# A change to a kernel

A Trainium2 kernel in raw Bass for eight cores. Each change is traced through the code before it is run; then its result is given, and at the end why.

## The inputs

From the reference program:

~~~python
kernel_name = 'mk_seq_postln_d1_jaxref_r8_698a29'
_drawn_inputs = setup_inputs
def setup_inputs(seed: int=0):
    np.random.seed(seed)
    _w = jnp.asarray
    def _L0_attn_setup():
        import jax, jax.numpy as jnp
        import numpy as np
        B, L = (4, 256)
        D_MODEL, D_INNER, D_STATE, DT_RANK, D_CONV = (128, 256, 16, 64, 4)
        key = jax.random.key(seed)
        ks = jax.random.split(key, 10)
        s = lambda k, shape, sc: jax.random.normal(k, shape, dtype=jnp.float32) * sc
        return {'x': s(ks[0], (B, L, D_MODEL), 1.0), 'W_in': s(ks[1], (2 * D_INNER, D_MODEL), D_MODEL ** (-0.5)), 'conv_w': s(ks[2], (D_INNER, D_CONV), D_CONV ** (-0.5)), 'conv_b': s(ks[3], (D_INNER,), 0.02), 'A_log': jnp.log(jnp.arange(1, D_STATE + 1, dtype=jnp.float32)), 'D': jnp.ones((D_INNER,), dtype=jnp.float32), 'W_x': s(ks[4], (DT_RANK + 2 * D_STATE, D_INNER), D_INNER ** (-0.5)), 'W_dt': s(ks[5], (D_INNER, DT_RANK), DT_RANK ** (-0.5)), 'b_dt': s(ks[6], (D_INNER,), 0.02) - 4.0, 'W_out': s(ks[7], (D_MODEL, D_INNER), D_INNER ** (-0.5))}
    _L0_attn_in = _L0_attn_setup()
    def _L0_ffn_setup():
        import jax, jax.numpy as jnp
        import numpy as np
        E = 8
        K = 2
        D = 128
        P = 512
        key = jax.random.key(seed)
        ks = jax.random.split(key, 8)
        s = lambda fan_in: 1.0 / np.sqrt(fan_in)
        x = jax.random.normal(ks[0], (2, 256, D), dtype=jnp.float32)
        W1 = jax.random.normal(ks[1], (E, D, P), dtype=jnp.float32) * s(D)
        b1 = jax.random.normal(ks[2], (E, P), dtype=jnp.float32) * 0.01
        W2 = jax.random.normal(ks[3], (E, P, D), dtype=jnp.float32) * s(P)
        b2 = jax.random.normal(ks[4], (E, D), dtype=jnp.float32) * 0.01
        Wr = jax.random.normal(ks[5], (D, E), dtype=jnp.float32) * s(D)
        br = jax.random.normal(ks[6], (E,), dtype=jnp.float32) * 0.01
        return {'x': x, 'W1': W1, 'b1': b1, 'W2': W2, 'b2': b2, 'Wr': Wr, 'br': br}
    _L0_ffn_in = _L0_ffn_setup()
    _d = {'L0_attn_x': _L0_attn_in['x'], 'L0_attn_W_in': _L0_attn_in['W_in'], 'L0_attn_conv_w': _L0_attn_in['conv_w'], 'L0_attn_conv_b': _L0_attn_in['conv_b'], 'L0_attn_A_log': _L0_attn_in['A_log'], 'L0_attn_D': _L0_attn_in['D'], 'L0_attn_W_x': _L0_attn_in['W_x'], 'L0_attn_W_dt': _L0_attn_in['W_dt'], 'L0_attn_b_dt': _L0_attn_in['b_dt'], 'L0_attn_W_out': _L0_attn_in['W_out'], 'L0_ffn_W1': _L0_ffn_in['W1'], 'L0_ffn_b1': _L0_ffn_in['b1'], 'L0_ffn_W2': _L0_ffn_in['W2'], 'L0_ffn_b2': _L0_ffn_in['b2'], 'L0_ffn_Wr': _L0_ffn_in['Wr'], 'L0_ffn_br': _L0_ffn_in['br']}
    _x0 = _d['L0_attn_x']
    _d['L0_attn_x'] = jax.random.normal(jax.random.fold_in(jax.random.key(seed), 1), (4, 1024, 128), dtype=_x0.dtype)
    del _x0
    return _d
def setup_inputs(seed=0):
    import zlib
    import numpy as np
    out = dict(_drawn_inputs(seed))
    spreads = {'L0_attn_D': (1.0, 0.2)}
    factors = {'L0_attn_b_dt': 64.0,
     'L0_ffn_b1': 8.0,
     'L0_ffn_b2': 8.0,
     'L0_attn_W_x': 8.0,
     'L0_attn_W_dt': 8.0,
     'L0_attn_A_log': 8.0}
    for name, (base, spread) in spreads.items():
        noise = np.random.default_rng([zlib.crc32(name.encode()), seed]).standard_normal(out[name].shape)
        drawn = base * np.exp(spread * noise) if base else spread * noise
        out[name] = jnp.asarray(drawn.astype(out[name].dtype))
    for name, factor in factors.items():
        out[name] = (out[name] * factor).astype(out[name].dtype)
    return out
~~~

## The kernel

This version passes the check below. Parts that the changes do not touch are left out, as marked.

~~~python
from contextlib import ExitStack
import numpy as np
import concourse.bass as bass
from concourse import mybir
F32 = mybir.dt.float32
F32R = mybir.dt.float32r
ALU = mybir.AluOpType
ACT = mybir.ActivationFunctionType
AX_X = mybir.AxisListType.X
CORES = 8
P = 128
EPS = 1e-5
def mamba_moe_half(nc, xt, w_in_in, mats_in, wdt_in, vec_in, b2_in, w1_in, w2_in, out):
    DM, HALF = xt.shape[1:]
    TOKENS = 2 * HALF
    DI = wdt_in.shape[1]
    DH = DI // P
    RK = wdt_in.shape[0] - 1
    NS = (P - RK) // 4
    NE, PF = 2 * w1_in.shape[0], w1_in.shape[3]
    NC = PF // P
    TILES = HALF // P
    CHUNKS = 2
    TC = HALF // CHUNKS
    NT = TC // P
# ... lines 26 to 30 left out
    for name, width in widths:
        at[name] = slice(col, col + width)
        col += width
    NV = col
    NP = NS // 2
    PAIRS = CHUNKS * NP
    EF_RING, ABAR_RING, RING = 5, 6, 2
    Q = P // 2
    DG = DI // Q
    PAIR = DG * TC
    EXPERTS_HELD = 4
    HIDDEN = EXPERTS_HELD * NC
    FFN_AHEAD = 3
# ... lines 44 to 51 left out
    def sem(name):
        return ctx.enter_context(nc.semaphore(name))
    with ctx:
        mats = sb("mats", [P, 2 * DH + 2, P])
        wx, wout, ident, later_t = mats[:, 0:DH], mats[:, DH:2 * DH], mats[:, 2 * DH], mats[:, 2 * DH + 1]
# ... lines 57 to 65 left out
        a_exp, a_neg = sb("a_exp", [P, NS + NP]), sb("a_neg", [P, NS + NP])
# ... lines 67 to 73 left out
        gate = sb("gate", [P, DH, HALF])
# ... lines 75 to 78 left out
        h = [sb(f"h{i}", [P, DG, TC]) for i in range(RING)]
        hc = [sb(f"hc{i}", [P, DG, TC]) for i in range(RING)]
        carry = [sb(f"carry{c}", [P, NP, DG]) for c in range(CHUNKS)]
        h0_rows = [sb(f"h0_rows{i}", [P, DI]) for i in range(2)]
        gated_y = sb("gated_y", [P, DH, TC])
        x1 = sb("x1", [P, TILES, DM])
        w2_lo_late = sb("w2_lo_late", [P, NE // 2, NC, DM], F32R)
        x1t_hi, x1t_lo = ([sb(f"{n}{c}", [P, TC], F32R) for c in range(CHUNKS)] for n in ("x1t_hi", "x1t_lo"))
# ... lines 87 to 94 left out
        route_rows, b2_rows = sb("route_rows", [NE, TC]), sb("b2_rows", [NE, DM])
        weight = sb("weight", [P, NE, TC])
        weighted = [sb(f"weighted{i}", [P, TC]) for i in range(2)]
        total = [sb(f"total{i}", [P, TC]) for i in range(2)]
        w2 = sb("w2", [P, NE, NC, DM], scope=before_ctx)
        hidden = sb("hidden", [P, HIDDEN, TC], scope=before_ctx)
# ... lines 101 to 105 left out
        hidden_lo_ring = sb("hidden_lo", [P, HIDDEN, TC], F32R)
# ... lines 107 to 114 left out
        h_flat, hc_flat = (ring[1][:].rearrange("p g t -> p (g t)") for ring in (h, hc))
# ... lines 116 to 119 left out
        abar_of = [by_group(abar[:, n % ABAR_RING]) for n in range(PAIRS - 1)] + [by_group(ef_room[-1][:])]
        dt_after = h[0][:].rearrange("p g t -> p (g t)")[:, 0:2 * DI].rearrange("p (c d) -> p c d", c=2)
        b_warm_rows = gated_y[RK:RK + NS].rearrange("p i t -> p (i t)")
# ... lines 123 to 127 left out
        hidden_hi = hidden_hi_room[:, 0:EXPERTS_HELD, 0:NC * TC].rearrange("p e (c t) -> p e c t", c=NC)
        hidden_lo = hidden_lo_ring[:].rearrange("p (e c) t -> p e c t", c=NC)
        AB, C = ps("AB", [P, 2048]), ps("C", [P, 1024])
        A, B = AB[:, 0:1024], AB[:, 1024:2048]
# ... lines 132 to 139 left out
        b_rows, c_rows, drive = banks[0][:, 0:TC], banks[0][:, TC:2 * TC], by_group(B)
        h0_turn_bank = [banks[i][:, DI:DI + DG] for i in (7, 1)]
        h0_rows_bank = [banks[i][:, 0:DI] for i in (7, 1)]
        ysum_bank = banks[6]
# ... lines 144 to 146 left out
        attn_bank = [(banks[7], banks[0])[c][:, 0:TC] for c in range(CHUNKS)]
        x1t_bank = [(banks[1], banks[0])[c][:, 0:TC] for c in range(CHUNKS)]
        score_bank = [(banks[7], banks[0])[c][:, TC:TC + NT * NE] for c in range(CHUNKS)]
        route_bank = [(banks[1], banks[0])[c][0:NE, 0:TC] for c in range(CHUNKS)]
        sum_bank = banks[0][:, 0:TC]
        bias_bank = banks[1][:, TC:2 * TC]
        route_dram = nc.dram_tensor("route_scratch", (NE, TC), F32, kind="Internal").ap()
        w_xr_loaded, w_z_loaded = sem("w_xr_loaded"), sem("w_z_loaded")
        xw_loaded, xm_loaded, vec_loaded = sem("xw_loaded"), sem("xm_loaded"), sem("vec_loaded")
        mats_loaded, wdt_loaded, w1_loaded = sem("mats_loaded"), sem("wdt_loaded"), [sem(f"w1_loaded{i}") for i in range(4)]
        w2_loaded, b2_loaded = sem("w2_loaded"), sem("b2_loaded")
        dt_crossed, u_crossed = ([sem(f"{n}_crossed{c}") for c in range(CHUNKS)] for n in ("dt", "u"))
        dt_own, u_own, dt_own_moved = sem("dt_own"), [sem(f"u_own{c}") for c in range(CHUNKS)], sem("dt_own_moved")
        warmup_set, dve_set, pool_set, wr_split, select_set, picks_set, d_diag_ready, h0_cleared = (
            sem("warmup_set"), sem("dve_set"), sem("pool_set"), sem("wr_split"), sem("select_set"), sem("picks_set"),
            sem("d_diag_ready"), sem("h0_cleared"))
        xr_ready, conv_begun, conv_step = sem("xr_ready"), sem("conv_begun"), sem("conv_step")
        tapped_ready, pool_conv_step, last_ready, last_tapped = (
            sem("tapped_ready"), sem("pool_conv_step"), sem("last_ready"), sem("last_tapped"))
        xs_ready, z_ready, gate_ready = sem("xs_ready"), sem("z_ready"), sem("gate_ready")
        xdbl_w_ready, b_warm_ready, warm_copied, b_rows_copied = (
            sem("xdbl_w_ready"), sem("b_warm_ready"), sem("warm_copied"), sem("b_rows_copied"))
        xdbl_m_ready, main_copied, bc_ready = sem("xdbl_m_ready"), sem("main_copied"), sem("bc_ready")
        v_w_ready, v_m_ready, xst_ready = sem("v_w_ready"), sem("v_m_ready"), sem("xst_ready")
        late_summed, bc_rounded = sem("late_summed"), sem("bc_rounded")
        dt_w_ready, dt_m_ready, u_w_ready = sem("dt_w_ready"), sem("dt_m_ready"), sem("u_w_ready")
        a_exp_ready, a_ready, later_ready = sem("a_exp_ready"), sem("a_ready"), sem("later_ready")
        e_ready, f_dve, f_pool, h0_turned = sem("e_ready"), sem("f_dve"), sem("f_pool"), sem("h0_turned")
# ... lines 175 to 180 stand in the diff
        ln1_step, ln1_pow, ln1_done = sem("ln1_step"), sem("ln1_pow"), sem("ln1_done")
        ln2_step, ln2_pow, ln2_done = sem("ln2_step"), sem("ln2_pow"), sem("ln2_done")
        x1t_ready, x1t_hi_done, x1t_lo_done = sem("x1t_ready"), sem("x1t_hi_done"), sem("x1t_lo_done")
        score_ready, router_step, router_exp, route_turned, route_copied = (
            sem("score_ready"), sem("router_step"), sem("router_exp"), sem("route_turned"), sem("route_copied"))
        route_stored = sem("route_stored")
        weight_loaded = [sem(f"weight_loaded{i}") for i in range(4)]
        w1_hi_done, w1_split = sem("w1_hi_done"), sem("w1_split")
        w2_hi_done, w2_split = [sem(f"w2_hi_done{k}") for k in range(NE // 2)], [sem(f"w2_split{k}") for k in range(NE // 2)]
        hidden_hi_act, hidden_hi_dve, hidden_split = sem("hidden_hi_act"), sem("hidden_hi_dve"), sem("hidden_split")
        w1_ready, gelu_done, y_ready, y_taken, ffn_added = (
            sem("w1_ready"), sem("gelu_done"), sem("y_ready"), sem("y_taken"), sem("ffn_added"))
        bias_ready, bias_taken, term_weighed = sem("bias_ready"), sem("bias_taken"), sem("term_weighed")
        sum_ready, out_stored = sem("sum_ready"), sem("out_stored")
        def half_of(ring, e, j):
            return ring[:, e % EXPERTS_HELD, j * NC // 2:(j + 1) * NC // 2]
        def late_half(e, j):
            return wide_late[(2 * e + j) % 4].rearrange("p (c t) -> p c t", c=NC // 2)
        def hidden_room_free(engine, e):
            engine.wait_ge(scan_done, PAIRS)
            engine.wait_ge(y_ready, NE + e - EXPERTS_HELD + 1)
        TERMS = NE + 1
        def tokens(c):
            return slice(c * TC, (c + 1) * TC)
        def tiles(c):
            return slice(c * NT, (c + 1) * NT)
        LATE, EARLY = slice(TILES // 2, TILES), slice(0, TILES // 2)
# ... lines 208 to 214 left out
        def half_of_channels(j):
            return slice(j * Q, (j + 1) * Q)
        def over_groups(rows):
            return rows.unsqueeze(1).to_broadcast([P, DG, TC])
        block = ctx.enter_context(nc.Block())
        @block.sync
        def _(sp):
# ... lines 222 to 228 left out
            def cross_dt(c):
                sp.wait_ge(dt_m_ready, c + 1)
                for j in range(2):
                    sp.dma_start(dt_both[half_of_channels(1 - j), j::2, tokens(c)],
                                 dt_m[half_of_channels(j), :, tokens(c)]).then_inc(dt_crossed[c], 16)
            def cross_u(c):
                for j in range(2):
                    sp.wait_ge(u_own[c], j + 1)
                    sp.dma_start(u_both[half_of_channels(1 - j), j::2, tokens(c)],
                                 u_both[half_of_channels(j), j::2, tokens(c)]).then_inc(u_crossed[c], 16)
# ... lines 239 to 241 left out
            for j in range(2):
                sp.dma_start(dt_both[half_of_channels(j), j::2, tokens(1)],
                             dt_m[half_of_channels(j), :, tokens(1)]).then_inc(dt_own_moved, 16)
# ... lines 245 to 248 left out
            sp.wait_ge(route_copied, CHUNKS)
# ... lines 250 to 255 left out
            sp.dma_start(out[0:TC].rearrange("(t p) c -> p t c", p=P), x1[:, tiles(0), :]).then_inc(out_stored, 16)
            sp.wait_ge(ln2_done, CHUNKS)
            sp.dma_start(out[(CHUNKS - 1) * TC:].rearrange("(t p) c -> p t c", p=P),
                         x1[:, tiles(CHUNKS - 1), :]).then_inc(out_stored, 16)
            sp.wait_ge(out_stored, 16 * CHUNKS)
        @block.gpsimd
        def _(pool):
# ... lines 263 to 268 left out
            def over_partitions(rows):
                return rows.unsqueeze(2).to_broadcast([P, 2 * NS, Q])
            def rest_of_w1(k):
                two = slice(2 * k, 2 * k + 2)
                pool.wait_ge(w1_hi_done, k + 1)
                pool.tensor_tensor(w1_lo[:, two], w1_raw[:, two], w1_hi[:, two].bitcast(F32), ALU.subtract).then_inc(w1_split, 1)
            def decay_rates():
                pool.wait_ge(vec_loaded, 16)
                pool.wait_ge(pool_set, 4)
                pool.tensor_tensor(a_exp[:], euler[:, 0:1].to_broadcast([P, NS + NP]), alog, ALU.pow).then_inc(a_exp_ready, 1)
                pool.wait_ge(a_exp_ready, 1)
                pool.tensor_scalar(a_neg[:], a_exp[:], -1.0, None, ALU.mult).then_inc(a_ready, 1)
            def conv_by_pool():
                i = channels_of(BY_POOL)
                pool.wait_ge(last_ready, 1)
                for back in range(1, TAPS):
                    pool.tensor_scalar(tapped[:, back - 1, 0:back], last_kept[:, TAPS - 1 - back:], conv_w[:, i, TAPS - 1 - back:TAPS - back],
                                       None, ALU.mult).then_inc(last_tapped, 1)
                pool.wait_ge(last_tapped, TAPS - 1)
                pool.wait_ge(conv_begun, BY_POOL + 1)
                for back in range(1, TAPS):
# ... lines 290 to 292 left out
                    pool.tensor_tensor(xs_m[:, i], xs_m[:, i], tapped[:, back - 1], ALU.add).then_inc(pool_conv_step, 1)
            def own_dt():
                pool.wait_ge(u_own[0], 2)
                for j in range(2):
                    p = half_of_channels(j)
                    pool.tensor_copy(dt_both[p, j::2, tokens(0)], dt_m[p, :, tokens(0)]).then_inc(dt_own, 1)
            def own_u():
                pool.wait_ge(dt_m_ready, 2)
                pool.wait_ge(xs_ready, 2 * DH)
                for j in range(2):
                    p = half_of_channels(j)
                    pool.tensor_tensor(u_both[p, j::2, tokens(1)], dt_m[p, :, tokens(1)], xs_m[p, :, tokens(1)],
                                       ALU.mult).then_inc(u_own[1], 1)
            def d_row(i):
                pool.tensor_scalar(d_diag[:, i, :], ident, d_skip[:, i:i + 1], None, ALU.mult).then_inc(d_diag_ready, 1)
# ... lines 308 to 310 left out
            pool.tensor_tensor(select[:], over_partitions(ident[:, RK:RK + 2 * NS]), over_partitions(ident[:, RK + 2 * NS:P]),
                               ALU.add).then_inc(select_set, 1)
# ... lines 313 to 319 left out
            for s in range(BY_DVE, NS):
                pool.wait_ge(e_ready, s + BY_DVE + 1)
                pool.tensor_tensor(ef[s % EF_RING][:], ef[s % EF_RING][:], u_w[:], ALU.mult).then_inc(f_pool, 1)
            def power(step, value, done, v, r):
                pool.wait_ge(step, value)
                pool.tensor_tensor(r[:], v[:], minus_half[:], ALU.pow).then_inc(done, 1)
            def route_exp(c):
                pool.wait_ge(router_step, ROUTER_STEPS * c + 3)
                pool.tensor_tensor(e_below[:], euler[:], below[:], ALU.pow).then_inc(router_exp, 1)
            def add_term(m):
                pool.wait_ge(term_weighed, m + 1)
                if m == 0:
                    pool.tensor_tensor(total[0][:], x1[:, tiles(0), :].rearrange("p t d -> p (t d)"), weighted[0][:],
                                       ALU.add).then_inc(ffn_added, 1)
# ... lines 334 to 343 stand in the diff
                if 2 * k < NE // 2:
                    pool.wait_ge(y_ready, 2 * k + 2)
                pool.tensor_tensor(w2_lo[k], w2[:, 2 * k:2 * k + 2], w2_hi[k].bitcast(F32), ALU.subtract).then_inc(w2_split[k], 1)
            LN = 2 * NT + 1
            rest_of_w1(0)
            rest_of_w1(1)
            rest_of_w1(2)
            rest_of_w1(3)
            power(ln1_step, LN, ln1_pow, vareps, rstd)
            rest_of_w2(2)
            route_exp(0)
            pool.wait_ge(router_step, ROUTER_STEPS)
            rest_of_w2(3)
            add_term(0)
            add_term(1)
            add_term(2)
            rest_of_w2(0)
            add_term(3)
            add_term(4)
            rest_of_w2(1)
            add_term(5)
            add_term(6)
            power(ln1_step, 2 * LN, ln1_pow, vareps, rstd)
# ... lines 367 to 376 stand in the diff
        def _(act):
            act.dma_start(vec[:], vec_in).then_inc(vec_loaded, 16)
            act.preload_act_table(ACT.Silu)
            def conv_begin(k):
                dst = xs_w if k < DH else xs_m[:]
                i = channels_of(k)
                act.wait_ge(xr_ready, k + 1)
                act.activation(dst[:, i, :], xr_bank[k], ACT.Identity, bias=conv_b[:, i:i + 1],
                               scale=conv_w[:, i, TAPS - 1:TAPS]).then_inc(conv_begun, 1)
            def silu_x(k):
# ... lines 387 to 401 left out
            def gate_z(i):
                act.wait_ge(z_ready, i + 1)
                act.activation(gate[:, i, :], z_bank[i], ACT.Silu).then_inc(gate_ready, 1)
# ... lines 405 to 423 left out
            for k, half in enumerate((LATE, EARLY)):
                act.wait_ge(v_w_ready, k + 1)
                act.activation(dt_w[:, half], vw_bank[:, half], ACT.Softplus).then_inc(dt_w_ready, 1)
            for c in range(CHUNKS):
                act.wait_ge(v_m_ready, c + 1)
                act.activation(dt_m[:, :, tokens(c)], vm_bank[c], ACT.Softplus).then_inc(dt_m_ready, 1)
# ... lines 430 to 434 left out
            def decay(n):
                c, k = divmod(n, NP)
                act.wait_ge(dt_crossed[c], 16 * 2)
                act.wait_ge(*((dt_own, 2) if c == 0 else (dt_own_moved, 16 * 2)))
                if n == PAIRS - 1:
# ... lines 440 to 442 left out
                act.activation(abar_of[n], dt_both[:, :, tokens(c)], ACT.Exp,
# ... lines 444 to 449 left out
            def carry_out(k):
                act.wait_ge(scan_done, k + 1)
                act.copy(carry[1][:, k, :], h[k % RING][:, :, TC - 1]).then_inc(carried, 1)
# ... lines 453 to 456 left out
            for s in range(BY_DVE):
                for k, half in enumerate((LATE, EARLY)):
# ... lines 459 to 464 left out
            for k in range(NP):
# ... lines 466 to 480 left out
            for n in range(NP + 1, PAIRS - 2):
                decay(n)
                if n == NP + 1:
                    carry_out(NP - 1)
            decay(PAIRS - 2)
            decay(PAIRS - 1)
# ... lines 487 to 490 left out
            def x1_hi(c):
                act.wait_ge(x1t_ready, c + 1)
                act.copy(x1t_hi[c][:], x1t_bank[c]).then_inc(x1t_hi_done, 1)
# ... lines 494 to 496 left out
            def weigh_term(m):
                if m == 1:
                    act.wait_ge(bias_ready, 1)
                    act.copy(weighted[1][:], bias_bank).then_inc(term_weighed, 1)
# ... lines 501 to 504 left out
                if m > 1:
                    act.wait_ge(ffn_added, m - 1)
                for t in range(NT):
                    w = slice(t * P, (t + 1) * P)
                    ins = act.activation(weighted[m % 2][:, w], y_of[e][:, w], ACT.Copy, scale=route[:, t, e:e + 1])
                ins.then_inc(term_weighed, 1)
            def gelus(c):
                for pair in range(NE * NC // 2):
# ... lines 513 to 522 left out
                    if E < EXPERTS_HELD:
                        act.wait_ge(w1_split, E + 1)
                    if c == 0 and E * NC >= HIDDEN:
                        act.wait_ge(y_ready, E - EXPERTS_HELD + 1)
                    for i in range(2):
                        before = wide[G % 2][:, i * TC:(i + 1) * TC] if c == 0 else late_half(e, j)[:, i]
# ... lines 529 to 545 left out
        def _(dve):
# ... lines 547 to 550 left out
            def conv_taps(k):
# ... lines 552 to 557 left out
                for back in range(1, TAPS):
# ... lines 559 to 561 left out
                    kept = slice(back, HALF) if k < DH else slice(0, HALF)
                    behind = xr_bank[k][:, 0:HALF - back] if k < DH else xr_back(i, back)
                    ins = dve.scalar_tensor_tensor(out=dst[:, i, kept], in0=behind, scalar=tap, in1=dst[:, i, kept],
                                                   op0=ALU.mult, op1=ALU.add)
# ... lines 566 to 573 left out
            dve.tensor_tensor(fold[:], ident[:, 0:Q], ident[:, Q:P], ALU.add).then_inc(picks_set, 1)
            dve.tensor_reduce(turn_pick[:], ident.rearrange("p (t r) -> p r t", t=TILES)[:, 0:2, :], AX_X, ALU.add).then_inc(picks_set, 1)
            def u_of_warm(k, half):
                dve.wait_ge(dt_w_ready, k + 1)
                dve.tensor_tensor(u_w[:, half], xst_bank[:, half], dt_w[:, half], ALU.mult).then_inc(u_w_ready, 1)
            lo = slice(RK + 2 * NS, P)
# ... lines 580 to 585 left out
            dve.tensor_tensor(dt_after[:, 1], dt_w[:, TILES - 2], dt_w[:, TILES - 1], ALU.add).then_inc(late_summed, 1)
# ... lines 587 to 595 left out
            dve.tensor_tensor(dt_after[:, 0], dt_after[:, 1], dt_w[:, 1], ALU.add).then_inc(late_summed, 1)
            dve.wait_ge(dt_m_ready, 1)
            dve.wait_ge(xs_ready, 2 * DH)
            for j in range(2):
                p = half_of_channels(j)
                dve.tensor_tensor(u_both[p, j::2, tokens(0)], dt_m[p, :, tokens(0)], xs_m[p, :, tokens(0)],
                                  ALU.mult).then_inc(u_own[0], 1)
# ... lines 603 to 609 left out
            for s in range(BY_DVE):
                for k, half in enumerate((LATE, EARLY)):
                    dve.wait_ge(e_ready, 2 * s + k + 1)
                    dve.tensor_tensor(ef[s][:, half], warm_decay[k], u_w[:, half], ALU.mult).then_inc(f_dve, 1)
            def drive_in(n):
                c = n // NP
# ... lines 616 to 619 left out
                dve.tensor_tensor(drive, u_both[:, :, tokens(c)], over_groups(b_rows), ALU.mult).then_inc(drive_done, 1)
            def scan(n):
                c, k = divmod(n, NP)
                dve.wait_ge(drive_done, n + 1)
                dve.wait_ge(abar_ready, n + 1)
                if n == 1:
                    dve.wait_ge(dt_crossed[1], 16 * 2)
                    dve.wait_ge(dt_own_moved, 16 * 2)
                    dve.wait_ge(u_own[1], 2)
                dve.wait_ge(*((carry_ready, k + 1) if c == 0 else (carried, k + 1)))
                if n >= RING:
# ... lines 631 to 636 stand in the diff
            def times_c(n):
                dve.wait_ge(scan_done, n + 1)
                dve.wait_ge(c_ready, n + 1)
# ... lines 640 to 653 stand in the diff
                    dve.bn_stats(st[:, i, :], bank[:, i * P:(i + 1) * P]).then_inc(step, 1)
                dve.wait_ge(step, first + NT)
                for i in range(NT):
                    dve.bn_aggr(mv[:, i, :], st[:, i, :]).then_inc(step, 1)
                dve.wait_ge(step, first + 2 * NT)
                dve.tensor_scalar(ve[:], mv[:, :, 1], EPS, None, ALU.add).then_inc(step, 1)
            def normalise(c, bank, powered, mv, r, done):
                dve.wait_ge(powered, c + 1)
                for i in range(NT):
                    ins = dve.tensor_scalar(x1[:, c * NT + i, :], bank[:, i * P:(i + 1) * P], mv[:, i, 0:1], r[:, i:i + 1],
                                            ALU.subtract, ALU.mult)
                ins.then_inc(done, 1)
            def x1_lo(c):
                dve.wait_ge(x1t_hi_done, c + 1)
                dve.tensor_tensor(x1t_lo[c][:], x1t_bank[c], x1t_hi[c][:].bitcast(F32), ALU.subtract).then_inc(x1t_lo_done, 1)
            def over_experts(column):
                return column.unsqueeze(2).to_broadcast([P, NT, NE])
            def router(c):
# ... lines 672 to 674 left out
                dve.tensor_tensor(score[:], score_bank[c].rearrange("p (t e) -> p t e", t=NT),
                                  br.unsqueeze(1).to_broadcast([P, NT, NE]), ALU.add).then_inc(router_step, 1)
# ... lines 677 to 689 left out
                dve.tensor_tensor_scan(rank[:].rearrange("p t e -> p (t e)"), not_first[:].rearrange("p t e -> p (t e)"),
                                       equal[:].rearrange("p t e -> p (t e)"), 0.0, ALU.mult,
                                       ALU.add).then_inc(router_step, 1)
                dve.tensor_reduce(n_above[:], above[:], AX_X, ALU.add).then_inc(router_step, 1)
                step(8)
                dve.tensor_scalar(room[:], n_above[:], -1.0, 2.0, ALU.mult, ALU.add).then_inc(router_step, 1)
# ... lines 696 to 698 left out
                dve.tensor_tensor(rank[:], rank[:], equal[:], ALU.mult).then_inc(router_step, 1)
                step(11)
                dve.tensor_tensor(chosen[:], rank[:], above[:], ALU.add).then_inc(router_step, 1)
# ... lines 702 to 704 left out
                dve.tensor_tensor(emask[:], escore[:], chosen[:], ALU.mult).then_inc(router_step, 1)
                step(14)
                dve.tensor_reduce(esum[:], emask[:], AX_X, ALU.add).then_inc(router_step, 1)
                step(15)
                dve.reciprocal(einv[:], esum[:]).then_inc(router_step, 1)
                step(16)
                if c > 0:
                    dve.wait_ge(route_turned, c)
                    dve.wait_ge(term_weighed, TERMS)
                dve.tensor_tensor(route[:], emask[:], over_experts(einv[:]), ALU.mult).then_inc(router_step, 1)
            def weigh(e):
# ... lines 716 to 722 stand in the diff
                hidden_room_free(dve, e)
                dve.wait_ge(hidden_hi_act, e + 1)
                dve.tensor_tensor(half_of(hidden_lo, e, 0), late_half(e, 0), half_of(hidden_hi, e, 0).bitcast(F32),
                                  ALU.subtract).then_inc(hidden_split, 1)
                dve.wait_ge(gelu_done, (NE + e) * NC // 2 + 2)
                dve.tensor_copy(half_of(hidden_hi, e, 1), late_half(e, 1)).then_inc(hidden_hi_dve, 1)
                dve.wait_ge(hidden_hi_dve, e + 1)
                dve.tensor_tensor(half_of(hidden_lo, e, 1), late_half(e, 1), half_of(hidden_hi, e, 1).bitcast(F32),
                                  ALU.subtract).then_inc(hidden_split, 1)
            normed2 = (total[0][:], sum_bank)
            def norm2_begin(c):
                dve.wait_ge(*((ffn_added, TERMS), (sum_ready, 1))[c])
                statistics(c, normed2[c], stats2, meanvar2, vareps2, ln2_step)
            def norm2_end(c):
                normalise(c, normed2[c], ln2_pow, meanvar2, rstd2, ln2_done)
            def norm1_begin(c):
                dve.wait_ge(attn_ready, c + 1)
                statistics(c, attn_bank[c], stats, meanvar, vareps, ln1_step)
            def norm1_end(c):
                normalise(c, attn_bank[c], ln1_pow, meanvar, rstd, ln1_done)
            for n in range(NP):
                drive_in(n)
# ... lines 745 to 751 stand in the diff
            norm1_end(0)
            drive_in(9)
            x1_lo(0)
            scan(9)
            times_c(9)
            router(0)
            drive_in(10)
            scan(10)
            times_c(10)
            for n in range(11, PAIRS):
                drive_in(n)
                scan(n)
                times_c(n)
            gate_y(1)
            norm1_begin(1)
# ... lines 767 to 778 stand in the diff
                    norm2_end(0)
            norm2_begin(1)
            norm2_end(1)
        @block.tensor
        def _(pe):
            pe.wait_ge(warmup_set, 1)
            for _ in range(3):
                pe.matmul(banks[7], warmup[:, 0:P], warmup[:, 0:512], start=True, stop=True)
            pe.wait_ge(w_xr_loaded, 16)
            pe.wait_ge(xw_loaded, 16)
            for k in range(2 * DH):
# ... lines 790 to 812 left out
            for t in range(TILES):
                for i in range(DH):
                    ins = pe.transpose(xst_bank[:, t, i * P:(i + 1) * P], xs_w[:, i, t * P:(t + 1) * P], ident)
# ... lines 816 to 828 left out
            for t in range(TILES):
                ins = pe.matmul(bw_bank[:, t, :], b_warm_rows[:, t * P:(t + 1) * P], ident[RK:RK + NS, RK:RK + NS], start=True, stop=True)
# ... lines 831 to 833 left out
            for c in range(CHUNKS):
                for i in range(DH):
                    ins = pe.matmul(vm_bank[c][:, i, :], wdt[:, i * P:(i + 1) * P], dt_rank_m[:, tokens(c)], start=True, stop=True)
# ... lines 837 to 840 left out
            pe.wait_ge(dt_w_ready, 2)
            pe.matmul(later_bank[:, EARLY, :], later_t, dt_w[:, EARLY, :], start=True, stop=False)
            pe.wait_ge(late_summed, 2)
            pe.matmul(later_bank[:, EARLY, :], ones[:], dt_after, start=False, stop=True).then_inc(later_ready, 1)
            def skip_in(c):
                if c == 0:
                    pe.wait_ge(bc_ready, 1)
                    pe.wait_ge(d_diag_ready, DH)
                else:
                    pe.wait_ge(gated, c)
                for i in range(DH):
# ... lines 852 to 860 stand in the diff
            def spread(bank, row, n, ready):
                c = n // NP
                pe.matmul(bank, select[RK:P, row:row + 2].rearrange("p r q -> p (r q)"),
                          bc_parts[RK:P, tokens(c)], start=True, stop=True).then_inc(ready, 1)
            def rows_of_b(n):
                if n == 0:
                    pe.wait_ge(select_set, 1)
                    pe.wait_ge(u_w_ready, 2)
                else:
                    pe.wait_ge(drive_done, n)
                spread(b_rows, 2 * (n % NP), n, b_ready)
            def rows_of_c(n):
                pe.wait_ge(drive_done, n + 1)
                if n > 0:
                    pe.wait_ge(hc_done, n)
                spread(c_rows, NS + 2 * (n % NP), n, c_ready)
            def rows_for(n):
                rows_of_c(n)
                if n + 1 < PAIRS:
# ... lines 880 to 891 left out
                                    ef[s % EF_RING][:, t, :], start=(j == 0), stop=(j == 1))
                ins.then_inc(ef_read, 1)
            def turn_states(k):
                if k == 0:
                    pe.wait_ge(picks_set, 2)
                pe.wait_ge(h0_copied, k + 1)
                for g in range(DG):
                    for j in range(2):
                        ins = pe.matmul(h0_turn_bank[k % 2][j * Q:(j + 1) * Q, g:g + 1], h0_rows[k % 2][:, g * Q:(g + 1) * Q],
                                        turn_pick[:, j:j + 1], start=True, stop=True)
                ins.then_inc(h0_turned, 1)
            def residual(c):
                if c > 0:
                    pe.wait_ge(hc_done, PAIRS)
                else:
                    pe.wait_ge(carry_ready, NP)
                for t in range(NT):
# ... lines 909 to 917 stand in the diff
            def x1_turn(c):
                pe.wait_ge(ln1_done, c + 1)
                for t in range(NT):
                    ins = pe.transpose(x1t_bank[c][:, t * P:(t + 1) * P], x1[:, c * NT + t, :], ident)
                ins.then_inc(x1t_ready, 1)
            def split_product(bank, lhs_hi, lhs_lo, rhs_hi, rhs_lo, first=True, last=True, rhs_lo_ready=None):
                pe.matmul(bank, lhs_lo, rhs_hi, start=first, stop=False)
                pe.matmul(bank, lhs_hi, rhs_hi, start=False, stop=False)
                if rhs_lo_ready is not None:
                    pe.wait_ge(*rhs_lo_ready)
                return pe.matmul(bank, lhs_hi, rhs_lo, start=False, stop=last)
            def scores(c):
                pe.wait_ge(x1t_lo_done, c + 1)
                if c == 0:
                    pe.wait_ge(wr_split, 2)
                for t in range(NT):
                    w = slice(t * P, (t + 1) * P)
                    ins = split_product(score_bank[c][:, t * NE:(t + 1) * NE], x1t_hi[c][:, w], x1t_lo[c][:, w], wr_hi[:], wr_lo[:])
                ins.then_inc(score_ready, 1)
            def first_layer(c, e):
                for k in range(0, NC, 2):
                    G = (NE * NC * c + NC * e + k) // 2
                    if c == 0 and e % 2 == 0 and k == 0:
                        pe.wait_ge(w1_split, e // 2 + 1)
                    if e + k == 0:
                        pe.wait_ge(x1t_hi_done, c + 1)
                    if G == 0:
                        pe.wait_ge(e_ready, NS + BY_DVE)
                    half = 2 * e + k // 2
                    if c > 0 and half >= 4:
                        pe.wait_ge(hidden_split, half - 3)
                    elif G >= 2 and (c == 0 or half < 2):
                        pe.wait_ge(gelu_done, G - 1)
                    bank = wide[G % 2] if c == 0 else wide_late[half % 4]
                    for j in range(2):
                        w = slice((k + j) * P, (k + j + 1) * P)
                        ins = split_product(bank[:, j * TC:(j + 1) * TC], w1_hi[:, e, w], w1_lo[:, e, w], x1t_hi[c][:],
                                            x1t_lo[c][:], rhs_lo_ready=(x1t_lo_done, c + 1) if e + k + j == 0 else None)
                    ins.then_inc(w1_ready, 1)
            def second_layer(c, e):
                E = NE * c + e
                if E == 0:
                    pe.wait_ge(w2_loaded, 16)
                    pe.wait_ge(router_step, 1)
                if E == 1:
                    pe.wait_ge(term_weighed, 2)
                if E >= 2:
                    pe.wait_ge(*((term_weighed, E) if E < NE + 2 else (y_taken, E - 1 - NE)))
                if c > 0:
                    pe.wait_ge(w2_split[e // 2], 1)
                    for k in range(NC):
                        if k % 2 == 0:
                            pe.wait_ge(hidden_split, 2 * e + k // 2 + 1)
                        i, hi, lo = e % (EXPERTS_HELD), w2_hi[e // 2][:, e % 2, k, :], w2_lo[e // 2][:, e % 2, k, :]
                        ins = split_product(y_of[E][:, 0:TC], hi, lo, hidden_hi[:, i, k], hidden_lo[:, i, k], k == 0, k == NC - 1)
                    ins.then_inc(y_ready, 1)
                    return
                for k in range(NC):
                    if k % 2 == 0:
                        pe.wait_ge(gelu_done, (NC * E + k) // 2 + 1)
                    for t in range(NT):
                        w = slice(t * P, (t + 1) * P)
                        ins = pe.matmul(y_of[E][:, w], hidden[:, (NC * E + k) % HIDDEN, w], w2[:, e, k, :],
                                        start=(k + t == 0), stop=(k == NC - 1 and t == NT - 1))
                ins.then_inc(y_ready, 1)
            def bias_term():
                pe.wait_ge(b2_loaded, 16)
                pe.wait_ge(route_copied, 1)
                for t in range(NT):
                    w = slice(t * P, (t + 1) * P)
                    ins = pe.matmul(bias_bank[:, w], route_rows[:, w], b2_rows[:], start=(t == 0), stop=(t == NT - 1))
                ins.then_inc(bias_ready, 1)
            def route_turn(c):
                pe.wait_ge(router_step, ROUTER_STEPS * (c + 1))
                for t in range(NT):
# ... lines 993 to 1009 stand in the diff
                    ins = pe.matmul(sum_bank[:, w], weighted[(NE - 1) % 2][:, w], ident, start=False, stop=(t == NT - 1))
                ins.then_inc(sum_ready, 1)
            skip_in(0)
            rows_of_b(0)
            start_state(0)
            start_state(1)
            turn_states(0)
            rows_for(0)
            start_state(2)
            start_state(3)
            for k in range(NP - 1):
# ... lines 1021 to 1023 left out
                if k > 0:
                    sum_pair(k - 1)
                if k + 2 < NP:
# ... lines 1027 to 1029 left out
            sum_pair(NP - 2)
            rows_for(NP - 1)
            residual(0)
            sum_pair(NP - 1)
# ... lines 1034 to 1036 left out
            sum_pair(8)
# ... lines 1038 to 1040 left out
            first_layer(0, 0)
            first_layer(0, 1)
            sum_pair(9)
            route_turn(0)
            first_layer(0, 2)
            rows_for(10)
            second_layer(0, 0)
            bias_term()
            sum_pair(10)
            rows_for(11)
            for k in range(1, 5):
                second_layer(0, k)
                first_layer(0, k + 2)
                sum_pair(10 + k)
# ... lines 1055 to 1062 stand in the diff
            second_layer(0, 7)
            scores(1)
            first_layer(1, 0)
            for e in range(1, FFN_AHEAD):
# ... lines 1067 to 1076 stand in the diff
    batches, length, width = x.shape
    half = length // 2
    per_batch = CORES // batches
    w_x = np.asarray(inputs["L0_attn_W_x"])
    w_dt = np.asarray(inputs["L0_attn_W_dt"])
    inner, rank = w_dt.shape
    halves = lambda v: np.asarray(v).reshape(inner // P, P).T
    every = lambda v: np.broadcast_to(np.asarray(v), (P, len(v)))
    conv_w = np.asarray(inputs["L0_attn_conv_w"])
    b1 = np.asarray(inputs["L0_ffn_b1"])
    vec = np.concatenate([
# ... lines 1088 to 1095 left out
        np.eye(P, dtype=np.float32)[:, None], np.tri(P, k=-1, dtype=np.float32)[:, None]], axis=1)
# ... lines 1097 to 1108 left out
    for core in range(CORES):
# ... lines 1110 to 1126 left out
~~~

## The check

Each version is built for the chip and then run in the instruction-level simulator with its race detector on. The run must end, and the outputs must be finite and agree with the reference within bounds. A version can fail by a data race, a semaphore race, a deadlock, NaN or inf, wrong values, a read of memory that it has not written, or a refusal by the build. The simulator fills memory that was never written with NaN and refuses most reads of bytes that still belong to an earlier tile.

## Change 1, to the kernel above

~~~diff
--- before.py
+++ after.py
@@ -175,6 +175,7 @@
         carry_ready, carried = sem("carry_ready"), sem("carried")
         abar_ready, b_ready, c_ready = sem("abar_ready"), sem("b_ready"), sem("c_ready")
         drive_done, scan_done, hc_done, hc_summed = sem("drive_done"), sem("scan_done"), sem("hc_done"), sem("hc_summed")
+        hc_half, gated_half = sem("hc_half"), sem("gated_half")
         h0_copied, b_warm_cleared = sem("h0_copied"), sem("b_warm_cleared")
         ef_read = sem("ef_read")
         gated, attn_ready = sem("gated"), sem("attn_ready")
@@ -334,10 +335,16 @@
                     return
                 pool.wait_ge(ffn_added, m)
                 pool.tensor_tensor(total[0][:], total[0][:], weighted[m % 2][:], ALU.add).then_inc(ffn_added, 1)
+            def add_x1():
+                pool.wait_ge(y_taken, 1)
+                pool.wait_ge(x1t_lo_done, CHUNKS)
+                for k, part in enumerate((x1t_hi, x1t_lo)):
+                    if k > 0:
+                        pool.wait_ge(ffn_added, TERMS + k)
+                    pool.tensor_tensor(total[1][:], total[1][:], part[1][:].bitcast(F32), ALU.add).then_inc(ffn_added, 1)
             def add_expert(e):
                 pool.wait_ge(y_taken, e + 1)
-                if e > 1:
-                    pool.wait_ge(ffn_added, TERMS + e - 1)
+                pool.wait_ge(ffn_added, TERMS + e + 1)
                 pool.tensor_tensor(total[1][:], total[1][:], weighted[e % 2][:], ALU.add).then_inc(ffn_added, 1)
             def rest_of_w2(k):
                 pool.wait_ge(w2_hi_done[k], 1)
@@ -367,10 +374,11 @@
             add_term(7)
             route_exp(1)
             add_term(8)
+            add_x1()
             add_expert(1)
             add_expert(2)
             power(ln2_step, LN, ln2_pow, vareps2, rstd2)
-            for e in range(3, NE - 2):
+            for e in range(3, NE - 1):
                 add_expert(e)
             power(ln2_step, 2 * LN, ln2_pow, vareps2, rstd2)
         @block.scalar
@@ -631,6 +639,8 @@
                     dve.wait_ge(hc_done, n - RING + 1)
                     dve.wait_ge(carried, min(n - RING + 1, NP))
                 for g in range(DG):
+                    if n == NP and g == 2:
+                        gate_y(0)
                     ins = dve.tensor_tensor_scan(h[n % RING][:, g], abar_of[n][:, g], drive[:, g],
                                                  carry[c][:, k, g:g + 1], ALU.mult, ALU.add)
                 ins.then_inc(scan_done, 1)
@@ -640,14 +650,21 @@
                 dve.wait_ge(b_ready, min(n + 2, PAIRS))
                 if n >= RING:
                     dve.wait_ge(hc_summed, n - RING + 1)
+                if n == PAIRS - 1:
+                    for i in range(DH):
+                        two = slice(2 * i, 2 * i + 2)
+                        rows = c_rows.unsqueeze(1).to_broadcast([P, 2, TC])
+                        dve.tensor_tensor(hc[n % RING][:, two], h[n % RING][:, two], rows, ALU.mult).then_inc(*((hc_done, 1) if i else (hc_half, 1)))
+                    return
                 dve.tensor_tensor(hc[n % RING][:], h[n % RING][:], over_groups(c_rows), ALU.mult).then_inc(hc_done, 1)
             def gate_y(c):
                 dve.wait_ge(hc_summed, NP * (c + 1))
                 dve.wait_ge(gate_ready, DH)
                 if c > 0:
                     dve.wait_ge(attn_ready, c)
-                dve.tensor_tensor(gated_y[:], ysum_bank.rearrange("p (h t) -> p h t", h=DH), gate[:, :, tokens(c)],
-                                  ALU.mult).then_inc(gated, 1)
+                for i in range(DH):
+                    dve.tensor_tensor(gated_y[:, i], ysum_bank[:, i * TC:(i + 1) * TC], gate[:, i, tokens(c)],
+                                      ALU.mult).then_inc(*((gated, 1) if i else (gated_half, 1)))
             def statistics(c, bank, st, mv, ve, step):
                 first = (2 * NT + 1) * c
                 for i in range(NT):
@@ -716,7 +733,7 @@
                 dve.wait_ge(y_ready, NE + e + 1)
                 dve.wait_ge(weight_loaded[e // 2], 16)
                 if e > 0:
-                    dve.wait_ge(ffn_added, TERMS + max(e - 2, 0))
+                    dve.wait_ge(ffn_added, TERMS + (e if e > 2 else 0))
                 dve.scalar_tensor_tensor(out=(weighted[e % 2] if e else total[1])[:], in0=y_of[NE + e][:, 0:TC],
                                          scalar=b2[:, e:e + 1], in1=weight[:, e, :], op0=ALU.add, op1=ALU.mult).then_inc(y_taken, 1)
             def split_hidden(e):
@@ -745,7 +762,6 @@
                 scan(n)
                 times_c(n)
             drive_in(8)
-            gate_y(0)
             scan(8)
             norm1_begin(0)
             times_c(8)
@@ -767,12 +783,12 @@
             norm1_end(1)
             x1_lo(1)
             router(1)
-            for e in range(FFN_AHEAD):
+            for e in range(EXPERTS_HELD):
                 split_hidden(e)
             for e in range(NE):
                 weigh(e)
-                if e + FFN_AHEAD < NE:
-                    split_hidden(e + FFN_AHEAD)
+                if e + EXPERTS_HELD < NE:
+                    split_hidden(e + EXPERTS_HELD)
                 if e == 1:
                     norm2_begin(0)
                 if e == 2:
@@ -852,9 +868,11 @@
                     pe.matmul(ysum_bank[:, i * TC:(i + 1) * TC], d_diag[:, i, :], xs_m[:, i, tokens(c)], start=(i == 0),
                               stop=False)
             def sum_pair(n):
-                pe.wait_ge(hc_done, n + 1)
+                pe.wait_ge(*((hc_half, 1) if n == PAIRS - 1 else (hc_done, n + 1)))
                 for g in range(DG):
                     i, q = divmod(g, 2)
+                    if n == PAIRS - 1 and g == 2:
+                        pe.wait_ge(hc_done, n + 1)
                     ins = pe.matmul(ysum_bank[q * Q:(q + 1) * Q, i * TC:(i + 1) * TC], fold[:], hc[n % RING][:, g, :],
                                     start=False, stop=(n % NP == NP - 1 and i == DH - 1))
                 ins.then_inc(hc_summed, 1)
@@ -909,9 +927,9 @@
                     first = HALF + c * TC + t * P
                     pe.matmul(attn_bank[c][:, t * P:(t + 1) * P], x_sb[:, first:first + P], ident, start=(t == 0), stop=False)
             def out_projection(c):
-                pe.wait_ge(gated, c + 1)
-                for t in range(NT):
-                    for i in range(DH):
+                for i in range(DH):
+                    pe.wait_ge(*((gated, c + 1) if i else (gated_half, c + 1)))
+                    for t in range(NT):
                         ins = pe.matmul(attn_bank[c][:, t * P:(t + 1) * P], gated_y[:, i, t * P:(t + 1) * P], wout[:, i, :],
                                         start=False, stop=(t == NT - 1 and i == DH - 1))
                 ins.then_inc(attn_ready, 1)
@@ -993,17 +1011,10 @@
                     ins = pe.transpose(route_bank[c][:, t * P:(t + 1) * P], route[:, t, :], ident)
                 ins.then_inc(route_turned, 1)
             def sum_turn():
+                pe.wait_ge(ffn_added, TERMS + NE)
                 for t in range(NT):
                     w = slice(t * P, (t + 1) * P)
-                    pe.matmul(sum_bank[:, w], ident, x1[:, NT + t, :], start=(t == 0), stop=False)
-                pe.wait_ge(y_taken, NE - 1)
-                for t in range(NT):
-                    w = slice(t * P, (t + 1) * P)
-                    pe.matmul(sum_bank[:, w], weighted[(NE - 2) % 2][:, w], ident, start=False, stop=False)
-                pe.wait_ge(ffn_added, TERMS + NE - 3)
-                for t in range(NT):
-                    w = slice(t * P, (t + 1) * P)
-                    pe.matmul(sum_bank[:, w], total[1][:, w], ident, start=False, stop=False)
+                    pe.matmul(sum_bank[:, w], total[1][:, w], ident, start=(t == 0), stop=False)
                 pe.wait_ge(y_taken, NE)
                 for t in range(NT):
                     w = slice(t * P, (t + 1) * P)
@@ -1055,8 +1066,8 @@
                 rows_for(11 + k)
             second_layer(0, 5)
             first_layer(0, 7)
+            sum_pair(15)
             residual(1)
-            sum_pair(15)
             out_projection(1)
             second_layer(0, 6)
             x1_turn(1)
@@ -1067,10 +1078,14 @@
                 first_layer(1, e)
                 if e == ROUTE_AFTER[1]:
                     route_turn(1)
-            for e in range(NE):
+            second_layer(1, 0)
+            first_layer(1, FFN_AHEAD)
+            for e in range(1, NE):
                 second_layer(1, e)
-                if e + FFN_AHEAD < NE:
-                    first_layer(1, e + FFN_AHEAD)
+                if e == 1:
+                    first_layer(1, FFN_AHEAD + 1)
+                if e + FFN_AHEAD + 1 < NE:
+                    first_layer(1, e + FFN_AHEAD + 1)
             sum_turn()
 def layout(inputs):
     x = np.asarray(inputs["L0_attn_x"])
~~~

### Trace

1. The diff, in order:
   - New semaphores `hc_half` and `gated_half`.
   - Pool: `add_x1` adds `x1t_hi[1]` and `x1t_lo[1]` into `total[1]`, `add_expert` has a new threshold, and the expert loop is extended.
   - DVE: `gate_y(0)` moves inside `scan(8)`, `times_c(15)` and `gate_y` are split in two, `weigh` has a new threshold, and four `split_hidden` calls run ahead instead of three.
   - PE: `sum_pair(15)` waits in halves, and `out_projection` loops over `i` first.
   - PE: `sum_turn` loses its x1 and `weighted[0]` products, `residual(1)` follows `sum_pair(15)`, and the second chunk's layers are reordered.

2. Constants. RK=64 gives NS=16, NP=8 and PAIRS=16. HALF=512, TC=256, NT=2, DH=2, DG=4, NE=8, PF=512, NC=4 and TERMS=9. RING=2.

3. `add_x1` and the `ffn_added` counts. The nine `add_term` calls reach 9. `add_x1` reaches 10, waits `TERMS + k` = 10, then reaches 11. `add_expert(e)` waits `TERMS + e + 1`: e=1 waits 11 and gives 12; e=3 waits 13 and gives 14; the last, e=6 from `range(3, NE - 1)`, waits 16 and gives 17. `sum_turn` waits `TERMS + NE` = 17, so every threshold agrees with its producer.

4. Does anything order the first `add_x1` add behind the writes it reads? `total[1]` is written by `weigh(0)`, whose increment is the first of `y_taken`, and Pool waits `y_taken, 1`. `x1t_lo[1]` is covered by `x1t_lo_done, CHUNKS`; `x1_lo(1)` itself waited `x1t_hi_done, 2`, so `x1t_hi[1]` is covered too. The Trainium skill warns that consecutive Pool instructions are no barrier between cores. The second add and `add_expert(1)` both touch `total[1]` and both wait on the previous increment. The first add has no `ffn_added` wait, but `add_term(8)` touches `total[0]` and `weighted[0]`, not `total[1]`.

5. Can the first add's increment meet the `ffn_added >= 9` wait in place of `add_term(8)`? The first add no longer gets that order through `weigh(1)`, since `y_taken` 1 comes from `weigh(0)`. Both increments come from one in-order Pool queue, which the Trainium skill describes as strict FIFO. With each core serving the same 16 partitions in both, an instruction is complete only after all its cores finish, and each core takes them in order. The later instruction therefore cannot complete first. `rest_of_w1` has the same form, with intermediate `w1_split` waits. Closed.

6. `weigh(e)` reuses `weighted[e % 2]`. For e=1 and 2 it waits 9, so all term adds have read the slot. For e=3 it waits 12, exactly `add_expert(1)`; for e=7 it waits 16, exactly `add_expert(5)`. No overwrite of an unread slot is possible.

7. Values of the sum. `split_product(y_of[E], w2, hidden)` leaves channels on partitions and tokens along the free axis, which is the layout of `x1t_hi`/`x1t_lo`. The product with `ident` turns `total[1]` back to tokens by channels. The sum hi+lo stands for x1 to within the rounding of the low part. Expert 0 is in `total[1]`, 1 to 6 are added, and 7 comes from `weighted[1]` after `y_taken, NE`. Nothing is missing or doubled. In bank 0, `start=(t == 0)` clears the bits, t=1 overwrites fresh columns, and the last product accumulates.

8. `times_c(15)`. Groups 0:2 increment `hc_half`, groups 2:4 increment `hc_done` to 16. `sum_pair(15)` reads g=0,1 after `hc_half, 1` and g=2,3 after `hc_done, 16`. It writes bank 6 while DVE still reads `c_rows` in bank 0, so no bank is shared. `residual(1)` overwrites bank 0 only after `hc_done, PAIRS`, by which time both halves have read it.

9. `gate_y` and `out_projection`. The halves read `ysum_bank[:, i*TC:(i+1)*TC]`, columns 0–255 and 256–511, as before. PE takes i=0 after `gated_half` and i=1 after `gated`. Its output goes to bank 7 for c=0 and bank 0 for c=1, neither being bank 6. `residual` opens the accumulation with the only start; swapping the loops leaves stop on the final matmul. `skip_in(1)` waits `gated, 1`, after both reads. `gate_y(1)` still waits `attn_ready, 1` before rewriting `gated_y`.

10. Can `gate_y(0)` inside `scan(8)` deadlock? It waits `hc_summed, 8`, from `sum_pair(7)`, which needs `hc_done, 8`; `times_c(7)` precedes it on DVE. The PE calls before it, `rows_for(7)` and `residual(0)`, need `drive_done` 8 and `carry_ready`. The waits of `scan(8)` now come before the gate: `drive_done` 9, `abar_ready` 9, `carried` 7, `hc_done` 7. Their printed producers are DVE and ACT work on earlier pairs, not `out_projection(0)`. ACT lines 466–480 are left out. The scan increment stays on the last group.

11. The PE order in chunk 1 is first 0, 1, 2; second 0; first 3; second 1; first 4, 5; second 2; first 6; second 3; first 7; then second 4 to 7. Each expert appears once. DVE order: splits 0–3, weigh 0, split 4, weigh 1, split 5, norm2_begin, weigh 2, split 6, norm2_end.

12. Does that order cycle? `split_hidden(3)` needs first 3, which follows second 0; second 0 needs `hidden_split` 2 and `term_weighed` 8, no `weigh`. First 5 (halves 10, 11) waits `hidden_split` 7 and 8, that is split 3. Second 2 waits `y_taken` 1, then first 6 waits `hidden_split` 10: split 4 needs `y_ready` 9 and first 4. First 7 waits 12: split 5 follows weigh 1, which needs `y_ready` 10. Second 4 waits `y_taken` 3. `norm2_end(0)` needs Pool's power after `add_expert(2)`, `y_taken` 3, already given by weigh 2. Split 7 needs `y_ready` 12 and first 7; second 7 follows. No cycle.

13. Slots under the new lead. Split 3 waits `y_ready` 8 and split 4 waits 9, so slot 0 is reused only after second 0. `wide_late[half % 4]` is rewritten only after split number half−4. The waits did not depend on the old call order.

14. The forecast is a pass. The riskiest new access is `add_x1` on `total[1]`, closed by `pool.wait_ge(y_taken, 1)` and the `TERMS + k` and `TERMS + e + 1` waits. What remains uncertain is left-out ACT lines and overlays.

Verdict before the run: it passes the check (chance of passing: 86 in 100).

### Result

The version passed the check. It also gave the right result on a Trainium2 chip.

## Why change 1 passed

A near version failed with a data race:

~~~text
PsumBankConflict: PSUM bank conflict (core 0): PE WRITE(AB) and the earlier DVE READ(AB) both use PSUM bank 0, partitions 0-31, and nothing orders them: the earlier instruction is DVE instruction #159 and engine PE is only synchronized with DVE instructions through #158.
Prior Instruction I-1067 : DVE TensorTensor out=[dt.float32@hc1_set+512:[[1024, 128], [1, 512]]] in=[dt.float32@h1_set+512:[[1024, 128], [1, 512]], dt.float32@AB_set+256:[[2048, 128], [0, 2], [1, 256]]] op=AluOpType.mult  update:S[hc_done]++1
[cut]
~~~

From that version to this one:

~~~diff
--- before.py
+++ after.py
@@ -921,5 +921,5 @@
             def residual(c):
                 if c > 0:
-                    pe.wait_ge(hc_half, 1)
+                    pe.wait_ge(hc_done, PAIRS)
                 else:
                     pe.wait_ge(carry_ready, NP)
@@ -1067,6 +1067,6 @@
             second_layer(0, 5)
             first_layer(0, 7)
+            sum_pair(15)
             residual(1)
-            sum_pair(15)
             out_projection(1)
             second_layer(0, 6)
~~~

The riskiest place is the split `times_c(15)`. Its first half increments `hc_half`; its second half still reads `c_rows`, which is `banks[0][:, TC:2 * TC]`, and only then increments `hc_done` to 16. `residual(1)` writes `attn_bank[1]`, which is `banks[0][:, 0:TC]`. The columns differ, but the bank is the same.

In the near version `residual(1)` waited `hc_half, 1` and stood before `sum_pair(15)`. The message names DVE #159, reading `AB_set+256` with `hc1_set+512`, 512 elements, updating `hc_done`: the second half of pair 15. PE was synchronized only through #158, which by the code's order is the first half. The message as shown prints no PE instruction. By the code it is `residual(1)`: the only PE writes between the first `hc_half` wait and `hc_done` 16 are its own, to bank 0, and those of `sum_pair(15)`, to bank 6.

This version closes it twice: `pe.wait_ge(hc_done, PAIRS)` in `residual`, and `sum_pair(15)` now ahead of it on PE, which itself waits `hc_done, n + 1` = 16 at `g == 2`. By the code either would order the pair; neither alone was run. `hc_half` is safe inside `sum_pair(15)` because those matmuls write bank 6.

The rule, from the message and the Trainium skill's PSUM page: TensorE and VectorE may not use one bank in the same 32-partition quadrant at once, even at disjoint columns. The skill adds that hardware raises `PSUM_COLLISION`. The near version on a chip: not run.

The trace in hindsight. The forecast was right. Step 8 decided it: it found the shared bank 0 and the wait `hc_done, PAIRS`, though it did not draw from the `hc_done` 16 wait of `sum_pair(15)`, now earlier on PE, that this wait already orders `residual(1)`.

Step 10 is false in "Their printed producers are DVE and ACT work on earlier pairs": `drive_done` 9 comes from `drive_in(8)`, the same pair. It is issued on DVE before `scan(8)`. `abar_ready` 9 is the same pair's too, from `decay(8)` on ACT, whose call stands in left-out lines. Neither is `out_projection(0)`, so the conclusion stands.

Step 10 also left ACT lines out of its proof, and step 14 left overlays open; the pass settles both for the simulated run, and the chip gave the right result.

To carry over. When an elementwise instruction is split so that PE can start after its first half, check for each PE write released by the half count whether the second half still reads the same PSUM bank, even in other columns.
